# A change to a kernel

A Trainium2 kernel in Tile for eight cores. Each change is traced through the code before it is run; then its result is given, and at the end why.

## The inputs

From the reference program:

~~~python
kernel_name = 'mk_flamingo_gated_d1_seqx_r4_231fa4'
~~~

The reference program's inputs, by name, type and shape, before any split over the cores:

~~~text
x: bfloat16 [8, 512, 256]
ctx_1024: bfloat16 [8, 512, 256]
g_xattn: bfloat16 [1]
g_ffn: bfloat16 [1]
L0_xattn_Wq: bfloat16 [256, 256]
L0_xattn_Wkv: bfloat16 [256, 512]
L0_xattn_Wout: bfloat16 [256, 256]
L0_xattn_bout: bfloat16 [256]
L0_ffn_w_red: bfloat16 [256, 16]
L0_ffn_wg: bfloat16 [8, 16]
L0_ffn_w1: bfloat16 [8, 256, 1024]
L0_ffn_b1: bfloat16 [8, 1024]
L0_ffn_w2: bfloat16 [8, 1024, 256]
L0_ffn_b2: bfloat16 [8, 256]
~~~

## The kernel

This version passes the check below. Parts that the changes do not touch are left out, as marked.

~~~python
import concourse.bass as bass
import concourse.tile as tile
from concourse import mybir
from concourse.libnrt import PhysicalAddress
from concourse.replica_groups import get_dma_mask_from_physical, logical_to_physical_core_id
F32 = mybir.dt.float32
BF = mybir.dt.bfloat16
F16 = mybir.dt.float16
I32 = mybir.dt.int32
ALU = mybir.AluOpType
ACTF = mybir.ActivationFunctionType
AX = mybir.AxisListType
ENG = mybir.EngineType
GROUP = [list(range(8))]
K = 4
SAFE = 75.0
class Model:
    def __init__(self):
        self.clk = dict.fromkeys("TVGS", 0.0)
        self.dep, self.key = 0.0, "T"
        self.cols = 0.0
        self.free = [0.0] * 3
        self.held = []
class Meter:
    def __init__(self, model, key, engine, cost):
        self.model, self.key, self.engine, self.cost = model, key, engine, cost
    def __getattr__(self, name):
# ... lines 28 to 30 left out
        def metered(*a, **k):
            m = self.model
            wait = 0.0 if m.key == self.key else 0.07
            m.clk[self.key] = max(m.clk[self.key], m.dep + wait) + self.cost(name, a, k)
            m.dep, m.key = m.clk[self.key], self.key
            if name == "matmul":
                m.cols += free_size(k["rhs"]) * k["lhsT"].shape[0] / 128
            return call(*a, **k)
        return metered
class Task:
    def __init__(self, model, gen):
        self.model, self.gen = model, gen
        self.dep, self.key, self.held, self.done = model.clk["T"], "T", [], False
        self.eng = next(gen)
    def step(self):
# ... lines 46 to 52 left out
        if self.eng[0] != "T" or self.done:
            m.free += [m.dep] * len(self.held)
            self.held.clear()
        self.eng = nxt
        m.held = []
def free_size(ap):
    if not hasattr(ap, "shape"):
        return 64
    n = 1
    for d in ap.shape[1:]:
        n *= d
    return n
def dve_us(name, a, k):
    ops = [x for x in [*a, *k.values()] if hasattr(x, "shape")]
    wide = any(x.dtype in (F32, I32) for x in ops if free_size(x) > 1)
    return 0.07 + max((free_size(x) for x in ops), default=64) / (960 if wide else 3840 if name == "tensor_copy" else 1920)
def pool_us(name, a, k):
    n = free_size(k.get("out", a[0] if a else None))
    return 0.2 + n * (0.16 if k.get("op") == ALU.pow else 0.0008)
def pe_us(name, a, k):
    rhs = k.get("rhs", a[1] if len(a) > 1 else None)
    n = free_size(k.get("rhs", a[0] if a else None))
    return max(0.13, 4 * n / 1950) if rhs.dtype == F32 else max(0.027, n / 1950 + 0.003)
def act_us(name, a, k):
    return 0.18 + free_size(a[0]) / 1400
def input_shard_spec():
    b = (("core_a", "core_b", "hbm"), None, None)
    return {"x": b, "ctx_1024": b}
def kernel(tc, ins, outs):
    nc = tc.nc
    M = Model()
    V, S, G, T = Meter(M, "V", nc.vector, dve_us), Meter(M, "S", nc.scalar, act_us), Meter(M, "G", nc.gpsimd, pool_us), Meter(M, "T", nc.tensor, pe_us)
# ... lines 85 to 87 left out
    with ExitStack() as st:
        man = st.enter_context(ExitStack())
        man.enter_context(tc.manual_schedule(engines={ENG.PE, ENG.Activation, ENG.DVE, ENG.Pool}))
        cst = st.enter_context(tc.tile_pool(name="cst", bufs=1))
        wk = st.enter_context(tc.tile_pool(name="wk", bufs=1))
        psx = st.enter_context(ExitStack())
        ps = psx.enter_context(tc.tile_pool(name="ps", bufs=2, space=bass.MemoryType.PSUM))
        def big(name, dt=F32, shape=(128, 2, 512)):
            return ps.tile(list(shape), dt, name=name, tag="big", bufs=2)
        def one(name, dt=F32, shape=(128, 512)):
            if M.free:
                M.dep = max(M.dep, min(M.free))
                M.free.remove(min(M.free))
                M.held.append(name)
            return ps.tile(list(shape), dt, name=name, tag="one", bufs=3)
        x_sb = cst.tile([128, 4, 256], BF, name="x_sb")
        c_sb = cst.tile([128, 4, 256], BF, name="c_sb")
        wkv = cst.tile([128, 2, 512], BF, name="wkv")
        wq = cst.tile([128, 2, 256], BF, name="wq")
        wo = cst.tile([128, 2, 256], BF, name="wo")
        wred = cst.tile([128, 2, 16], BF, name="wred")
        wg = cst.tile([8, 16], BF, name="wg")
        bb = cst.tile([128, 128], BF, name="bb")
        bo = cst.tile([128, 256], BF, name="bo")
        gx = cst.tile([128, 2], BF, name="gx")
        w1 = cst.tile([128, 8, 2, 1024], BF, name="w1")
        w2 = cst.tile([128, 8, 8, 256], BF, name="w2")
        wkv_d = ins["L0_xattn_Wkv"][:, :].rearrange("(k p) f -> p k f", p=128)
        nc.sync.dma_start(out=x_sb[:, 0:1], in_=x_d[:, 0:1])
        nc.scalar.dma_start(out=c_sb[:, 0:1], in_=c_d[:, 0:1])
        nc.sync.dma_start(out=wq[:], in_=ins["L0_xattn_Wq"][:, :].rearrange("(k p) f -> p k f", p=128))
        nc.scalar.dma_start(out=wkv[:, :, 0:256], in_=wkv_d[:, :, 0:256])
        nc.sync.dma_start(out=c_sb[:, 1:4], in_=c_d[:, 1:4])
        nc.sync.dma_start(out=x_sb[:, 1:4], in_=x_d[:, 1:4])
        nc.sync.dma_start(out=wkv[:, :, 256:512], in_=wkv_d[:, :, 256:512])
        zz = wk.tile([128, 512], BF, name="zz")
        V.memset(zz[:], 0.0)
        idb = cst.tile([128, 128], BF, name="idb")
        V.memset(idb[:], 1.0)
        G.affine_select(out=idb[:], in_=idb[:], pattern=[[-1, 128]], compare_op=ALU.is_equal, fill=0.0, base=0, channel_multiplier=1)
        mhalf = cst.tile([128, 4], F32, name="mhalf")
        V.memset(mhalf[:], -0.5)
        warm = wk.tile([128, 1], F32, name="warm")
        S.activation(warm[:], mhalf[:, 0:1], ACTF.Exp)
        hm = cst.tile([128, 8], BF, name="hm")
        V.memset(hm[:], 1.0)
        G.affine_select(out=hm[:], in_=hm[:], pattern=[[-16, 8]], compare_op=ALU.is_ge, fill=0.0, base=0, channel_multiplier=1)
        G.affine_select(out=hm[:], in_=hm[:], pattern=[[16, 8]], compare_op=ALU.is_ge, fill=0.0, base=15, channel_multiplier=-1)
        hme = cst.tile([128, 8, 128], BF, name="hme")
        V.tensor_copy(hme[:], hm[:].unsqueeze(2).to_broadcast([128, 8, 128]))
        vaug = cst.tile([128, 8, 16, 17], BF, name="vaug")
        V.memset(vaug[:, :, :, 16:17], 1.0)
        every = cst.tile([128, 8, 4, 256], BF, name="every")
        cc = st.enter_context(tc.collective(replica_groups=GROUP, shared_outs=[every[:]], sems=14))
        cT = cst.tile([128, 2, 512], BF, name="cT")
        xT = cst.tile([128, 2, 512], BF, name="xT")
        xn = cst.tile([128, 4, 256], BF, name="xn")
        kT = cst.tile([128, 2, 1024], BF, name="kT")
        qT = cst.tile([128, 2, 512], BF, name="qT")
        QE = {}
        mv4 = wk.tile([128, 4, 2], F32, name="mv4")
        st4 = wk.tile([128, 4, 6], F32, name="st4")
        rs4 = wk.tile([128, 4], F32, name="rs4")
        def ln1_stats(a, b):
            for j in range(a, b):
                V.bn_stats(out=st4[:, j], in_=x_sb[:, j])
        def ln1_rstd(a, b):
            for j in range(a, b):
                V.bn_aggr(out=mv4[:, j], in_=st4[:, j])
            V.tensor_scalar(out=rs4[:, a:b], in0=mv4[:, a:b, 1], scalar1=1e-5, scalar2=None, op0=ALU.add)
            G.tensor_tensor(out=rs4[:, a:b], in0=rs4[:, a:b], in1=mhalf[:, a:b], op=ALU.pow)
        def ln1_norm(a, b):
            for j in range(a, b):
                V.tensor_scalar(out=xn[:, j], in0=x_sb[:, j], scalar1=mv4[:, j, 0:1], scalar2=rs4[:, j:j + 1], op0=ALU.subtract, op1=ALU.mult)
        def ln1_T(a, b):
            yield "T"
            n = 128 * (b - a)
            p = one("ptx", BF, (128, 2, n))
            for j in range(a, b):
                for k in range(2):
                    T.transpose(p[:, k, 128 * (j - a):128 * (j - a) + 128], xn[:, j, 128 * k:128 * k + 128], idb[:])
            yield "V"
            V.tensor_copy(xT[:, :, 128 * a:128 * b], p[:])
        def proj(dst, w, col, src, eng):
            yield "T"
            n = src.shape[-1]
            p = one("pp")
            for k in range(2):
                T.matmul(p[:, 0:n], lhsT=w[:, k, col:col + 128], rhs=src[:, k], start=k == 0, stop=k == 1)
            yield "V"
            if eng is S:
                S.copy(dst, p[:, 0:n])
            else:
                V.tensor_copy(dst, p[:, 0:n])
        def vproj(src, base, j0, m):
            yield "T"
            p = one("pv")
            for jj in range(m):
                for k in range(2):
                    T.matmul(p[:, 256 * jj:256 * jj + 256], lhsT=src[:, k, 128 * (j0 + jj):128 * (j0 + jj) + 128], rhs=wkv[:, k, 256:512],
                             start=jj == 0 and k == 0, stop=k == 1, skip_group_check=True)
            yield "V"
            have_v.update(range(base, base + m))
            V.tensor_copy(vaug[:, base:base + m, :, 0:16], p[:, 0:256 * m].rearrange("p (a h d) -> p a h d", a=m, h=16))
        def expand(t):
            QE[t] = cst.tile([128, 2, 8, 128], BF, name="QE", tag="QE", bufs=2)
            for hf, h, n in [(0, 0, 4), (0, 4, 4), (1, 0, 8)] if t == 0 else [(0, 0, 8), (1, 0, 8)]:
                yield "V"
                V.tensor_tensor(
                    out=QE[t][:, hf, h:h + n],
                    in0=qT[:, hf, 128 * t:128 * t + 128].unsqueeze(1).to_broadcast([128, n, 128]),
                    in1=hme[:, h:h + n],
                    op=ALU.mult,
                )
        def now(gen):
            for _ in gen:
                pass
        def busy(n):
            pf = big("pf")
            for i in range(n):
                T.matmul(pf[:, 0], lhsT=zz[:, 0:128], rhs=zz[:], start=True, stop=True)
        busy(6)
        p0 = one("p0", BF, (128, 2, 128))
        for k in range(2):
            T.transpose(p0[:, k], c_sb[:, 0, 128 * k:128 * k + 128], idb[:])
        ln1_stats(0, 1)
        ln1_rstd(0, 1)
        S.copy(cT[:, :, 0:128], p0[:])
        busy(1)
        pk = one("pk", F32, (128, 2, 128))
        for hf in range(2):
            for k in range(2):
                T.matmul(pk[:, hf], lhsT=wkv[:, k, 128 * hf:128 * hf + 128], rhs=cT[:, k, 0:128], start=hf + k == 0, stop=k == 1, skip_group_check=True)
        S.copy(kT[:, :, 0:128], pk[:])
        ln1_norm(0, 1)
        xp = ln1_T(0, 1)
# ... lines 224 to 227 left out
        for k in range(2):
            for j in range(1, 4):
                T.transpose(pts[k][:, 128 * j:128 * j + 128], c_sb[:, j, 128 * k:128 * k + 128], idb[:])
        qp = [proj(qT[:, hf, 0:128], wq, 128 * hf, xT[:, :, 0:128], S if hf else V) for hf in range(2)]
        for g in qp + qp:
            next(g)
        S.copy(cT[:, 0, 128:512], pts[0][:, 128:512])
        V.tensor_copy(cT[:, 1, 128:512], pts[1][:, 128:512])
        now(qp[0])
# ... lines 237 to 239 left out
        def context_rest():
            yield from proj(kT[:, 1, 128:512], wkv, 128, cT[:, :, 128:512], V)
            have_k.update((1, 2, 3))
            yield from vproj(cT, 0, 0, 2)
            for hf in range(2):
                yield from proj(kT[:, hf, 512:640], wkv, 128 * hf, xT[:, :, 0:128], V)
            have_k.add(4)
            yield from vproj(cT, 2, 2, 2)
            yield from vproj(xT, 4, 0, 1)
# ... lines 249 to 261 left out
        def x_kv():
            for hf in range(2):
                yield from proj(kT[:, hf, 640:1024], wkv, 128 * hf, xT[:, :, 128:512], V)
            have_k.update((5, 6, 7))
            yield from vproj(xT, 5, 1, 1)
            yield from vproj(xT, 6, 2, 2)
        have_k, have_v = {0}, set()
        nc.sync.dma_start(out=wred[:], in_=ins["L0_ffn_w_red"][:, :].rearrange("(k p) f -> p k f", p=128))
        nc.sync.dma_start(out=wg[:], in_=ins["L0_ffn_wg"][:, :])
        nc.sync.dma_start(out=gx[:, 0:1], in_=ins["g_xattn"][:].partition_broadcast(128))
        nc.sync.dma_start(out=gx[:, 1:2], in_=ins["g_ffn"][:].partition_broadcast(128))
        nc.sync.dma_start(out=bo[:], in_=ins["L0_xattn_bout"][:].partition_broadcast(128))
        nc.sync.dma_start(out=wo[:], in_=ins["L0_xattn_Wout"][:, :].rearrange("(k p) f -> p k f", p=128))
        G.memset(bb[:], 0.0)
        nc.sync.dma_start(out=bb[0:64, :], in_=ins["L0_ffn_b1"][:, :].rearrange("e (f p) -> (e f) p", p=128))
        nc.sync.dma_start(out=bb[64:80, :], in_=ins["L0_ffn_b2"][:, :].rearrange("e (d p) -> (e d) p", p=128))
        for e in range(8):
            nc.sync.dma_start(out=w1[:, e], in_=ins["L0_ffn_w1"][e].rearrange("(k p) f -> p k f", p=128))
            nc.sync.dma_start(out=w2[:, e], in_=ins["L0_ffn_w2"][e].rearrange("(k p) f -> p k f", p=128))
        XA = cst.tile([128, 2, 768], BF, name="XA")
        XB = cst.tile([128, 2, 256], BF, name="XB")
        YRs = [cst.tile([128, 2, 512], BF, name=f"YR{i}")[:] for i in range(2)] + [c_sb[:].rearrange("p (k a) b -> p k (a b)", k=2)]
        YBs = [cst.tile([128, 2, 128], BF, name=f"YB{i}") for i in range(2)]
        idf = cst.tile([128, 128], F32, name="idf")
        idh = cst.tile([128, 128], F16, name="idh")
        ones = cst.tile([128, 128], BF, name="ones")
        ut = cst.tile([128, 128], BF, name="ut")
        iota = cst.tile([128, 384], F16, name="iota")
        pid4 = cst.tile([128, 4], F32, name="pid4")
        io8 = cst.tile([128, 8], F32, name="io8")
        ec = cst.tile([128, 8], F32, name="ec")
        AS = cst.tile([128, 4, 2, 256], BF, name="AS")
        def constants():
            yield "V"
            V.tensor_copy(idh[:], idb[:])
            yield "G"
            G.memset(idf[:], 1.0)
# ... lines 299 to 318 left out
        def bound():
            sq = wk.tile([128, 4096], BF, name="sq", tag="hT", bufs=2)
# ... lines 321 to 339 left out
            mx2 = wk.tile([128, 2], F32, name="mx2")
# ... lines 341 to 347 left out
            mxa = wk.tile([1, 2], F32, name="mxa")
            V.reduce_max(out=mxa[:], in_=pm[0:1, 0:256].rearrange("p (a b) -> p a b", a=2), axis=AX.X)
            fl = wk.tile([1, 1], F32, name="fl")
            V.tensor_tensor(out=fl[:], in0=mxa[:, 0:1], in1=mxa[:, 1:2], op=ALU.mult)
            flag = wk.tile([1, 1], I32, name="flag")
            V.tensor_scalar(out=flag[:], in0=fl[:], scalar1=(SAFE * 4.0) ** 2, scalar2=None, op0=ALU.is_gt)
            flag_box.append(flag)
        tg = wk.tile([128, 2], F32, name="tg")
        S.activation(tg[:], gx[:], ACTF.Tanh)
        x1 = cst.tile([128, 4, 256], F32, name="x1")
        gc = cst.tile([128, 2, 9], F32, name="gc")
        gcs = cst.tile([128, 2, 2, 9], BF, name="gcs")
        wgo = cst.tile([128, 2, 2, 9], BF, name="wgo")
        base9 = cst.tile([128, 4, 9], F32, name="base9")
        def gating_weights():
            yield "V"
            tbo = wk.tile([128, 256], F32, name="tbo")
# ... lines 365 to 370 left out
            csum = wk.tile([128, 16], F32, name="csum")
            V.tensor_scalar(out=csum[:], in0=pc[:, 0:16], scalar1=1.0 / 256, scalar2=None, op0=ALU.mult)
            wrc = wk.tile([128, 2, 16], F32, name="wrc")
            V.tensor_tensor(out=wrc[:], in0=wred[:], in1=csum[:].unsqueeze(1).to_broadcast([128, 2, 16]), op=ALU.subtract)
            wgf = wk.tile([8, 16], F32, name="wgf")
            wsq = wk.tile([8, 16], F32, name="wsq")
            wss = wk.tile([8, 1], F32, name="wss")
            half8 = wk.tile([8, 1], F32, name="half8")
# ... lines 379 to 394 left out
            wgT = wk.tile([16, 384], F32, name="wgT")
# ... lines 396 to 414 left out
            woT = wk.tile([128, 2, 256], BF, name="woT")
            V.tensor_copy(woT[:], pwo[:, 0:2])
            boT = wk.tile([128, 2, 128], BF, name="boT")
# ... lines 418 to 427 left out
            wgo_f = wk.tile([128, 2, 9], F32, name="wgo_f")
# ... lines 429 to 431 left out
            xr = wk.tile([128, 4, 2, 128], BF, name="xr", tag="hT", bufs=2)
# ... lines 433 to 450 left out
            bb9 = wk.tile([128, 9], F32, name="bb9")
# ... lines 452 to 456 left out
        xn2 = cst.tile([128, 4, 256], BF, name="xn2")
        ol = cst.tile([128, 4, 16], BF, name="ol")
        sc = cst.tile([128, 4], F32, name="sc")
        mis = ps.tile([128, 64, 8], F32, name="mis", tag="mis", bufs=1)
        XR = [cst.tile([128, 2, 512], BF, name=f"XR{e}") for e in range(8)]
        XRB = [cst.tile([128, 2, 128], BF, name=f"XRB{e}") for e in range(K)]
        YT = cst.tile([128, 2, 768], BF, name="YT")
        YTB = cst.tile([128, 2, 256], BF, name="YTB")
        permT = cst.tile([128, 3, 384], BF, name="permT")
        permTB = cst.tile([128, 128], BF, name="permTB")
        cA = cst.tile([1, 24], I32, name="cA")
        cB = cst.tile([1, 24], I32, name="cB")
# ... lines 469 to 473 left out
        es = cst.tile([128, 4, 8], F32, name="es")
        def load_regs(src, engines, lo, hi):
            _, v = nc.values_load_multi_w_load_instructions(src, engines=engines, min_val=lo, max_val=hi, skip_runtime_bounds_check_because=why)
            return list(v)
        nA = cst.tile([1, 8], F32, name="nA")
        posA = cst.tile([128, 3], F32, name="posA")
        posh = cst.tile([128, 3], F16, name="posh")
        def slots():
            below = wk.tile([128, 8], F32, name="below")
            V.tensor_copy(below[:], mis[:, 5])
            t = wk.tile([128, 3, 8], F32, name="slot")
            V.tensor_tensor(out=t[:], in0=mis[:, 0:3], in1=below[:].unsqueeze(1).to_broadcast([128, 3, 8]), op=ALU.add)
            V.tensor_tensor(out=t[:], in0=t[:], in1=ol[:, 0:3, 0:8], op=ALU.mult)
            V.reduce_sum(out=posA[:], in_=t[:], axis=AX.X)
            V.tensor_copy(posh[:], posA[:])
        def post_a(qt, po, a, b):
            n = b - a
            rc = wk.tile([128, 16, 1], F32, name="rc", tag="rc", bufs=2)
            V.reciprocal(out=rc[:, 0:n], in_=po[:, a:b, 16:17])
            V.tensor_tensor(out=AS[:, qt, 0].rearrange("p (h d) -> p h d", h=16)[:, a:b], in0=po[:, a:b, 0:16],
                            in1=rc[:, 0:n].to_broadcast([128, n, 16]), op=ALU.mult)
        stats = {}
        def odds(a, b):
            for qt in range(a, b):
                yield "V"
                lg, m8, rs = stats[qt]
                ld = wk.tile([128, 8], F32, name="ld", tag="ld", bufs=2)
                V.tensor_scalar(out=ld[:], in0=lg[:, 0:8], scalar1=m8[:, 0:1], scalar2=rs[:], op0=ALU.subtract, op1=ALU.mult)
                yield "G"
                G.tensor_tensor(out=es[:, qt], in0=ec[:], in1=ld[:], op=ALU.pow)
        def score(a, b):
            V.reduce_sum(out=sc[:, a:b], in_=es[:, a:b], axis=AX.X)
            V.reciprocal(out=sc[:, a:b], in_=sc[:, a:b])
            V.tensor_scalar(out=sc[:, a:b], in0=sc[:, a:b], scalar1=tg[:, 1:2], scalar2=None, op0=ALU.mult)
        def way_back():
            pbs = wk.tile([128, 384], F16, name="pbs")
            yield "V"
            V.tensor_copy(pbs[:], mis[:, 8:56].rearrange("p a b -> p (a b)"))
            for s in range(3):
                yield "V"
                V.tensor_scalar(out=permT[:, s], in0=pbs[:], scalar1=pid4[:, s:s + 1], scalar2=None, op0=ALU.is_equal)
            yield "T"
            p = one("ptb", BF, (128, 128))
            T.transpose(p[:], box["permB"][:], idb[:])
            yield "V"
            V.tensor_copy(permTB[:], p[:])
        def post_b(qt, box):
# ... lines 521 to 526 left out
            aT = wk.tile([128, 2, 128], BF, name="aT", tag="aT", bufs=2)
# ... lines 528 to 539 left out
            lg = wk.tile([128, 9], F32, name="lg", tag="lg", bufs=4)
            V.tensor_tensor(out=lg[:], in0=pl[:, 0:9], in1=base9[:, qt], op=ALU.add)
            m8 = wk.tile([128, 8], F32, name="m8", tag="m8", bufs=4)
            V.max(out=m8[:], in_=lg[:, 0:8])
            V.scalar_tensor_tensor(out=x1[:, qt], in0=pw2[:, 0:256], scalar=tg[:, 0:1], in1=x1[:, qt], op0=ALU.mult, op1=ALU.add)
            ix = wk.tile([128, 8], mybir.dt.uint32, name="ix", tag="ix", bufs=2)
            V.max_index(out=ix[:], in_max=m8[:], in_values=lg[:, 0:8])
            st6 = wk.tile([128, 6], F32, name="st6", tag="st6", bufs=2)
            V.bn_stats(out=st6[:], in_=x1[:, qt])
            ixf = wk.tile([128, 1], F32, name="ixf", tag="ixf", bufs=2)
            if qt == 3:
                below_k = wk.tile([128, 1], F32, name="below_k")
# ... lines 552 to 555 left out
            mv = wk.tile([128, 2], F32, name="mv", tag="mv", bufs=2)
            V.bn_aggr(out=mv[:], in_=st6[:])
            rs = wk.tile([128, 1], F32, name="rs", tag="rs", bufs=4)
# ... lines 559 to 576 left out
            if qt == 3:
                pos3 = wk.tile([128, 1], F32, name="pos3")
                junk = wk.tile([128, 8], F32, name="junk")
                V.scalar_tensor_tensor(out=junk[:], in0=prt[:, 0], scalar=1.0, in1=ol[:, 3, 0:8], op0=ALU.mult, op1=ALU.mult, accum_out=pos3[:])
                permB = wk.tile([128, 128], BF, name="permB")
                V.tensor_scalar(out=permB[:], in0=iota[:, 0:128], scalar1=pos3[:], scalar2=None, op0=ALU.is_equal)
            V.tensor_scalar(out=xn2[:, qt], in0=x1[:, qt], scalar1=mv[:, 0:1], scalar2=rs[:], op0=ALU.subtract, op1=ALU.mult)
            if qt == 3:
                both = wk.tile([1, 8], F32, name="both")
# ... lines 586 to 589 left out
            if qt == 2:
# ... lines 591 to 596 left out
                permA = cst.tile([128, 3, 384], BF, name="permA")
# ... lines 598 to 611 left out
                box["stA"], box["nA"] = v[0:8], v[8:16]
                box["stP"] = load_regs(cA[0:1, 0:8], (ENG.Pool,), 0, 384)
                for e in range(8):
                    if e % 2 == 0 and e:
                        yield "V"
                    V.tensor_copy(XR[e][:, :, 0:384], XA[:, :, bass.ds(box["stA"][e], 384)])
            if qt == 3:
                yield "T"
                p = one("pgatB", F32, (128, 2, 128))
                for k in range(2):
                    T.matmul(p[:, k], lhsT=xn2[:, 3, 128 * k:128 * k + 128], rhs=permB[:], start=k == 0, stop=True, skip_group_check=True)
                yield "S"
                S.copy(XB[:, :, 0:128], p[:])
                box["permB"] = permB
                yield "V"
                box["stB"] = load_regs(cB[0:1, 0:8], (ENG.DVE,), 0, 128)
                for e in range(K, 8):
                    V.tensor_copy(XR[e][:, :, bass.ds(box["nA"][e], 128)], XB[:, :, bass.ds(box["stB"][e - K], 128)])
                for e in range(K):
                    if e % 2 == 0:
                        yield "V"
                    V.tensor_copy(XRB[e][:], XB[:, :, bass.ds(box["stB"][e + 8 - K], 128)])
        def move(n, first, again):
            if not again:
                T.move_shape(tr[first:first + 4], [[(1, i)] for i in n])
                S.move_shape(ar[first:first + 4], [[(1, i), (512, 2)] for i in n])
                yield
                T.move_shape(tb[first:first + 4], [[(0, i)] for i in n])
                V.move_shape(vr[first:first + 4], [[(1, i)] for i in n])
            else:
                T.move_shape(tm, [[(1, i), (128, 4)] for i in n])
                yield
# ... lines 644 to 648 left out
        def extents_A():
            n = load_regs(cA[0:1, 16:16 + K], (ENG.PE, ENG.Activation, ENG.DVE), 1, 384)
            yield from move(n, 0, False)
        def extents_B():
            n = load_regs(cB[0:1, 16 - K:24 - K], (ENG.PE, ENG.Activation, ENG.DVE), 1, 512)
            yield
            yield from move(n[K:], K, False)
            yield
            yield from move(n[0:K], 0, True)
        def warm_up(n):
            for _ in range(n):
                T.matmul(mis[:, 8:64, :], lhsT=zz[:, 0:128], rhs=zz[:, 0:448], start=False, stop=True, skip_group_check=True)
        units = []
        for qt in range(4):
            kts = [0, 1, 2, 3, 4] if qt == 0 else [0, 4 + qt, 1, 2, 3] + [4 + i for i in range(qt)]
            for kt in kts:
                for hf in range(2):
                    units.append((qt, kt, hf, kt == kts[0] and hf == 0, kt == kts[-1] and hf == 1))
        prs, pos_ps, box, ready, exp_end = {}, {}, {}, {}, {}
        LAG = 3
        M.clk = {"T": 0.0, "V": 0.6, "G": 0.3, "S": 0.0}
        M.free = [0.0] * 3
        tasks = []
        def add(gen, front=False, dep=0.0):
            t = Task(M, gen)
            t.dep, t.urgent = max(t.dep, dep), front
            tasks.insert(0, t) if front else tasks.append(t)
            return t
        def run(t):
            t.step()
            if t.done:
                tasks.remove(t)
        def finish_task(t):
            while not t.done:
                run(t)
        def diag(u):
            return u < len(units) and units[u][1] == 4 + units[u][0]
        def fits(t, u):
            c, end = M.clk, exp_end[min(u, len(units) - 1)]
            if t.eng[0] == "T":
                need = int(t.eng[1:] or 1)
                free = sorted(M.free)
                return (t.dep <= c["T"] + (0.2 if t.urgent else -0.15) and c["T"] <= end - 0.55 and len(free) >= need and (not need or free[need - 1] <= c["T"] + 0.03))
            if t.eng == "V":
                return t.dep <= max(c["V"], c["T"]) + 0.3 and c["V"] <= end + (1.0 if t.urgent else 0.2)
            return t.dep <= max(c["G"], c["T"]) + 0.3 and c["G"] <= end + (-0.6 if not t.urgent and (diag(u + 1) or diag(u + 2)) else 0.3)
        def side(u):
            again = True
            while again:
                again = False
                for t in list(tasks):
                    if fits(t, u):
                        run(t)
                        again = True
                        break
        ctx_task = add(context_rest(), True)
        x_task = None
        con_task = add(constants())
        gat = bnd = kv_task = None
        filled = False
        exps, posts = {}, {}
        waiting = []
        for u in range(len(units) + LAG):
            M.cols = 0.0
            if u < len(units):
                qt, kt, hf, first, last = units[u]
                if first and qt in exps:
                    finish_task(exps[qt])
                while kt not in have_k:
                    run(ctx_task if kt < 5 else kv_task)
                sp = big("sp", F32, (128, 8, 128))
                M.dep, M.key = exp_end.get(u - 2, 0.0), "S"
                for q4 in range(2):
                    T.matmul(sp[:, 4 * q4:4 * q4 + 4, :], lhsT=kT[:, hf, 128 * kt:128 * kt + 128], rhs=QE[qt][:, hf, 4 * q4:4 * q4 + 4], start=True, stop=True)
                pr = prs[u] = wk.tile([128, 8, 128], BF, name="pr", tag="pr", bufs=5)
# ... lines 724 to 727 left out
                ready[u] = M.dep
                if u == len(units) - 1:
                    S.activation(warm[:], pr[:, 0, 0:1], ACTF.Gelu)
                    finish_task(posts[2])
                    now(extents_A())
            v = u - LAG
            if v >= 0:
                qt, kt, hf, first, last = units[v]
                if first:
                    M.dep, M.key, M.held = 0.0, "T", []
                    pos_ps[qt] = one("po", F32, (128, 16, 17))
                while kt not in have_v:
                    run(ctx_task if kt < 5 else kv_task)
                po = pos_ps[qt]
                pr = prs.pop(v)
                M.dep, M.key = ready[v], "S"
                for h in range(8):
                    T.matmul(po[:, 8 * hf + h, :], lhsT=pr[:, h, :], rhs=vaug[:, kt, 8 * hf + h, :], start=first and h == 0,
                             stop=last, skip_group_check=True)
                if last:
                    post_a(qt, po, 0, 16)
                    M.free.append(M.dep)
                    waiting.append((qt, M.dep))
            if u == 2:
                x_task = exps[1] = add(x_rest())
                x_task.urgent = True
            if kv_task is None and x_task and x_task.done:
                kv_task = add(x_kv(), True)
            if u == 9:
                finish_task(con_task)
                gat = add(gating_weights())
                bnd = add(bound())
                exps[2] = add(expand(2))
            if u == 23:
                exps[3] = add(expand(3), True)
            if "slow" not in box and bnd is not None and bnd.done and gat.done and (bnd.dep + 0.3 <= M.clk["T"] or u > 34):
                free = list(M.free)
                flreg = nc.values_load(flag_box[0][0:1, 0:1], min_val=0, max_val=1)
                slow_path(tc, flreg, qT, hm, kT, vaug, AS, idb, wk, one)
                M.free = free
                box["slow"] = flreg
                for k in M.clk:
                    M.clk[k] = max(M.clk["T"], M.clk[k]) + 1.0
            if 2 in stats and "odds" not in box:
                box["odds"] = add(odds(0, 3))
            if "slow" in box:
                for q, d in waiting:
                    posts[q] = add(post_b(q, box), q > 1, d)
                waiting.clear()
            side(u)
            if u < len(units) - 1:
                t = exp_end[u] - exp_end.get(u - 1, exp_end[u] - 1)
                if M.cols < 870 * t and M.clk["T"] < exp_end[u] - 0.5:
                    n = min(448, int(870 * t - M.cols) // 8 * 8 + 8)
                    M.dep = 0.0
                    T.matmul(mis[:, 8:8 + n // 8, :], lhsT=zz[:, 0:128], rhs=zz[:, 0:n], start=not filled, stop=True, skip_group_check=True)
                    filled = True
        M.clk["S"] = M.clk["T"] = max(M.clk.values())
        M.clk["S"] += 1.2
        gel = [0.0, 0.0]
        hTs, yps, hps = {}, {}, {}
        def sel(c, n):
            return idb[:, c:c + n].unsqueeze(2).to_broadcast([128, n, 512 // n])
        def upA(e, f2):
            if f2 == 0:
                hTs[e] = wk.tile([128, 8, 512], BF, name="hT", tag="hT", bufs=2)
            m = 384 if e < K else 512
            hp = big("hp")
            M.dep, M.key = gel[-2], "S"
            for ff in range(2):
                ft = 2 * f2 + ff
                o = hp[:, ff, 0:m].shape_from_register(tr[e])
                T.matmul(o, lhsT=bb[:], rhs=idb[:, 8 * e + ft:8 * e + ft + 1].to_broadcast([128, m]).shape_from_register(tb[e]), start=True, stop=False)
                for k in range(2):
                    T.matmul(o, lhsT=w1[:, e, k, 128 * ft:128 * ft + 128],
                             rhs=XR[e][:, k, 0:m].shape_from_register(tr[e]), start=False, stop=k == 1)
            S.activation(hTs[e][:, 2 * f2:2 * f2 + 2, 0:m].shape_from_register(ar[e]), hp[:, :, 0:m].shape_from_register(ar[e]), ACTF.Gelu)
            gel.append(M.clk["S"])
        def downA(e, f2):
            d = f2 // 2
            m = 384 if e < K else 512
            M.dep, M.held = 0.0, []
            if f2 % 2 == 0:
                yps[e, d] = one("yp")
            yp = yps[e, d]
            o = yp[:, 0:m].shape_from_register(tr[e])
            if f2 % 2 == 0:
                c = 64 + 2 * e + d
                T.matmul(o, lhsT=bb[:], rhs=idb[:, c:c + 1].to_broadcast([128, m]).shape_from_register(tb[e]), start=True, stop=False)
            for ft in range(4 * (f2 % 2), 4 * (f2 % 2) + 4):
                T.matmul(o, lhsT=w2[:, e, ft, 128 * d:128 * d + 128], rhs=hTs[e][:, ft, 0:m].shape_from_register(tr[e]), start=False, stop=ft == 7)
            if f2 % 2:
                V.tensor_copy(YRs[e % 3][:, d, 0:m].shape_from_register(vr[e]), yp[:, 0:m].shape_from_register(vr[e]))
                M.free.append(M.dep)
            if f2 == 3:
                (G if e < 6 else V).tensor_copy(YT[:, :, bass.ds(box["stP" if e < 6 else "stA"][e], 384)], YRs[e % 3][:, :, 0:384])
                box["endA"] = M.dep
                if e >= K:
                    V.tensor_copy(YTB[:, :, bass.ds(box["stB"][e - K], 128)], YRs[e % 3][:, :, bass.ds(box["nA"][e], 128)])
        def upB(e, f2):
            if f2 == 0:
                hTs[e] = wk.tile([128, 8, 128], BF, name="hTB", tag="hTB", bufs=2)
                hps[e] = big("hpB", F32, (128, 8, 128))
                M.dep, M.key = gel[-2], "S"
            hp = hps[e]
            if f2 % 2 == 0:
                T.matmul(hp[:, 2 * f2:2 * f2 + 4].shape_from_register(tm[e]), lhsT=bb[:], rhs=sel(8 * e + 2 * f2, 4).shape_from_register(tbB[e]),
                         start=True, stop=False, skip_group_check=True)
            for ft in range(2 * f2, 2 * f2 + 2):
                for k in range(2):
                    T.matmul(hp[:, ft].shape_from_register(tB[e]), lhsT=w1[:, e, k, 128 * ft:128 * ft + 128],
                             rhs=XRB[e][:, k].shape_from_register(tB[e]), start=False, stop=k == 1, skip_group_check=True)
            if f2 == 3:
                S.activation(hTs[e][:].shape_from_register(aB[e]), hp[:].shape_from_register(aB[e]), ACTF.Gelu)
                gel.append(M.clk["S"])
        def downB(e, f2):
            d = f2 // 2
            M.dep, M.held = 0.0, []
            if f2 == 0:
                yps[e] = one("ypB", F32, (128, 4, 128))
            yp = yps[e]
            if f2 == 0:
                T.matmul(yp[:].shape_from_register(tm[e]), lhsT=bb[:], rhs=sel(64 + 2 * e, 4).shape_from_register(tbB[e]),
                         start=True, stop=False, skip_group_check=True)
            for ft in range(4 * (f2 % 2), 4 * (f2 % 2) + 4):
                T.matmul(yp[:, d].shape_from_register(tB[e]), lhsT=w2[:, e, ft, 128 * d:128 * d + 128], rhs=hTs[e][:, ft, :].shape_from_register(tB[e]),
                         start=False, stop=ft == 7, skip_group_check=True)
            if f2 == 3:
                V.tensor_copy(YBs[e % 2][:].shape_from_register(vB[e]), yp[:, 0:2].shape_from_register(vB[e]))
                M.free.append(M.dep)
                V.tensor_copy(YTB[:, :, bass.ds(box["stB"][e + 8 - K], 128)], YBs[e % 2][:])
        Y = cst.tile([128, 4, 256], BF, name="Y")
        ob = cst.tile([128, 4, 256], BF, name="ob")
        out_v = outs[0].rearrange("r (j p) d -> p j r d", p=128)
        def send(h, engines, a, b):
            for arm in tc.SwitchCoreId(engines, n=256):
                rank = arm.logical % 8
                chip = arm.logical - rank
                phys = [logical_to_physical_core_id(chip + i, arm.node_id_4) for i in range(8)]
                masks = [get_dma_mask_from_physical(phys[i], phys[0]) for i in range(8)]
                if rank:
                    dst = PhysicalAddress.from_phys(phys[0], node_id=arm.node_id_4)
                    cc.remote_dma(every[:, rank, a:b], ob[:, a:b], remote_sem=cc.sems[7 * h + rank - 1],
                                  pid=dst.pnc, routing_id=dst.rid, dma_engine_mask=masks[rank])
                else:
                    if h == 0:
                        cc.wait_entry_barrier(synchronizes=[every[:]])
                    nc.sync.dma_start(out=out_v[:, a:b, 0], in_=ob[:, a:b])
                    for i in range(1, 8):
                        got = every[:, i, a:b]
                        cc.wait_inc(cc.sems[7 * h + i - 1], masks[i].bit_count(), acquire=[got])
                        queues = [nc.sync, nc.gpsimd, nc.scalar][:len(engines)]
                        queues[i % len(queues)].dma_start(out=out_v[:, a:b, i], in_=got)
        def turn(j, src, q, eng):
            p = one("pyt", BF, (128, 256))
            for d in range(2):
                T.transpose(p[:, 128 * d:128 * d + 128], src[:, d, 128 * q:128 * q + 128], idb[:])
            if eng is S:
                S.copy(Y[:, j], p[:])
            else:
                V.tensor_copy(Y[:, j], p[:])
        def place(j, perm, js):
            pz = one("pz")
            for q in js:
                T.matmul(pz[:, 0:256], lhsT=perm[q - js[0]], rhs=Y[:, q], start=q == js[0], stop=q == js[-1])
            V.scalar_tensor_tensor(out=ob[:, j], in0=pz[:, 0:256], scalar=sc[:, j:j + 1], in1=x1[:, j], op0=ALU.mult, op1=ALU.add)
        def ready_now(t):
            c = M.clk
            if t.eng[0] == "T":
                need = int(t.eng[1:] or 1)
                free = sorted(M.free)
                return t.dep <= c["T"] - 0.2 and len(free) >= need and (not need or free[need - 1] <= c["T"] + 0.03)
            return t.dep <= max(c[t.eng], c["T"]) + 0.3 and c[t.eng] <= c["T"] + 1.0
        def between():
            again = True
            while again:
                again = False
                for t in list(tasks):
                    if ready_now(t):
                        run(t)
                        again = True
                        break
        items = [(upA, downA, e) for e in range(8)] + [(upB, downB, e) for e in range(K)]
        last = len(items) - 1
        upA(0, 0)
        upA(0, 1)
        warm_up(1)
        run(posts[3])
        for k in range(3):
            T.matmul(mis[:, 8 + 16 * k:24 + 16 * k, :], lhsT=posh[:, k:k + 1].to_broadcast([128, 128]), rhs=idh[:], start=k == 0, stop=True, skip_group_check=True)
        run(posts[3])
        upA(0, 2)
# ... lines 920 to 923 left out
        for i in range(8):
# ... lines 925 to 929 left out
            if i == K:
                add(odds(3, 4))
                add(way_back())
            for f2 in range(4):
                (upA if i < 7 else upB)((i + 1) % 8, f2)
                downA(i, f2)
                if shapes is None and "permB" in box:
                    shapes = extents_B()
                if shapes is not None and (i >= K or i < K - 1) and i < 7:
                    next(shapes, None)
                between()
            if i == 6:
                score(0, 4)
        for t in list(tasks):
            finish_task(t)
        for f2 in range(4):
            upB(1, f2)
        for f2 in range(4):
            downB(0, f2)
        for q in range(3):
            turn(q, YT, q, S if q == 1 else V)
        for f2 in range(4):
            upB(2, f2)
        for j in range(3):
            place(j, [permT[:, q, 128 * j:128 * j + 128] for q in range(3)], [0, 1, 2])
        send(0, [ENG.Pool, ENG.SP], 0, 3)
        for e in range(1, K):
            for f2 in range(4):
                downB(e, f2)
            if 2 < e + 2 < K:
                for f2 in range(4):
                    upB(e + 2, f2)
        turn(3, YTB, 0, V)
        place(3, [permTB[:]], [3])
        man.close()
        send(1, [ENG.Pool, ENG.SP, ENG.Activation], 3, 4)
def slow_path(tc, flreg, qT, hm, kT, vaug, AS, idb, wk, one):
    nc = tc.nc
    V, S, G, T = nc.vector, nc.scalar, nc.gpsimd, nc.tensor
    o_flat = AS[:].rearrange("p q a d -> p (q a d)")
    with tc.If(flreg, preferred_fallthrough_block=False):
        s = wk.tile([128, 2048], F32, name="slow_s", tag="hT", bufs=2)
        w = wk.tile([128, 4096], BF, name="slow_w", tag="hT", bufs=2)
        small = wk.tile([128, 4], F32, name="slow_m")
        mask, p, pT = w[:, 0:896], w[:, 1024:2048], w[:, 2048:3072]
        G.memset(mask, 0.0)
        G.affine_select(out=mask, in_=mask, pattern=[[-1, 896]], compare_op=ALU.is_ge, fill=-1e30, base=384, channel_multiplier=1)
        sp = one("slow_sp")
        pt = one("slow_pt", BF, (128, 1024))
        for hf in range(2):
            with tc.For_i(0, 8) as hh:
                with tc.For_i(0, 4) as qt:
                    V.tensor_tensor(out=w[:, 3072:3200], in0=qT[:, hf, bass.ds(qt * 128, 128)],
                                    in1=hm[:, bass.ds(hh, 1)].to_broadcast([128, 128]), op=ALU.mult)
                    for half in range(2):
                        T.matmul(sp[:], lhsT=w[:, 3072:3200],
                                 rhs=kT[:, hf, 512 * half:512 * half + 512], start=True, stop=True)
                        if half == 0:
                            V.tensor_scalar(out=s[:, 0:512], in0=sp[:], scalar1=0.25, scalar2=None, op0=ALU.mult)
                        else:
                            V.scalar_tensor_tensor(out=s[:, 512:1024], in0=sp[:], scalar=0.25, in1=w[:, bass.ds(384 - qt * 128, 512)], op0=ALU.mult, op1=ALU.add)
                    V.reduce_max(out=small[:, 0:1], in_=s[:, 0:1024], axis=AX.X)
                    V.tensor_scalar(out=small[:, 1:2], in0=small[:, 0:1], scalar1=-1.0, scalar2=None, op0=ALU.mult)
                    S.activation(p, s[:, 0:1024], ACTF.Exp, bias=small[:, 1:2], accum_out=small[:, 2:3])
                    V.reciprocal(out=small[:, 3:4], in_=small[:, 2:3])
                    for kt in range(8):
                        T.transpose(pt[:, 128 * kt:128 * kt + 128], w[:, 1024 + 128 * kt:1152 + 128 * kt], idb[:])
                    V.tensor_copy(pT, pt[:])
                    for kt in range(8):
                        T.matmul(sp[:, 0:16], lhsT=w[:, 2048 + 128 * kt:2176 + 128 * kt],
                                 rhs=vaug[:, kt].rearrange("p h d -> p (h d)")[:, bass.ds(hf * 136 + hh * 17, 16)], start=kt == 0, stop=kt == 7)
                    V.tensor_scalar(out=o_flat[:, bass.ds(256 + hf * 128 + hh * 16 + qt * 512, 16)], in0=sp[:, 0:16], scalar1=small[:, 3:4], scalar2=None, op0=ALU.mult)
~~~

## The check

Each version is built for the chip and then run in the instruction-level simulator with its race detector on. The run must end, and the outputs must be finite and agree with the reference within bounds. A version can fail by a data race, a semaphore race, a deadlock, NaN or inf, wrong values, a read of memory that it has not written, or a refusal by the build. The simulator fills memory that was never written with NaN and refuses most reads of bytes that still belong to an earlier tile. Tile gives a tile its slot at its first write; tiles of one tag take their slots in the order in which the code first writes them, while other ready work may be reordered; a deadlock over slots is found when the kernel is built. The race detector takes semaphore waits and drains, with what follows from them, as order. Queue order serves between TensorE's matmuls and transposes, except in the row-tile case below; on another engine it does not order a compute instruction's write after an earlier compute instruction's read, whatever the distance. It also counts as data races, when nothing orders them, two engines on one PSUM bank and 32-partition quadrant, reads included; two matmuls from different row tiles of one tiling mode into one bank and quadrant; and two Pool instructions in which different Q7 cores both read or both write the same 16 partitions, the cores being counted from each operand's start partition. A wait on an engine's compute instruction covers its earlier compute instructions. Most reads of SBUF or PSUM bytes last written under another tensor's name are refused, padding included.

## Change 1, to the kernel above

~~~diff
--- before.py
+++ after.py
@@ -138,7 +138,7 @@
         vaug = cst.tile([128, 8, 16, 17], BF, name="vaug")
         V.memset(vaug[:, :, :, 16:17], 1.0)
         every = cst.tile([128, 8, 4, 256], BF, name="every")
-        cc = st.enter_context(tc.collective(replica_groups=GROUP, shared_outs=[every[:]], sems=14))
+        cc = st.enter_context(tc.collective(replica_groups=GROUP, shared_outs=[every[:]], sems=21))
         cT = cst.tile([128, 2, 512], BF, name="cT")
         xT = cst.tile([128, 2, 512], BF, name="xT")
         xn = cst.tile([128, 4, 256], BF, name="xn")
@@ -780,7 +780,7 @@
                 if M.cols < 870 * t and M.clk["T"] < exp_end[u] - 0.5:
                     n = min(448, int(870 * t - M.cols) // 8 * 8 + 8)
                     M.dep = 0.0
-                    T.matmul(mis[:, 8:8 + n // 8, :], lhsT=zz[:, 0:128], rhs=zz[:, 0:n], start=not filled, stop=True, skip_group_check=True)
+                    T.matmul(mis[:, 8:8 + n // 8, :], lhsT=zz[:, 0:128], rhs=zz[:, 0:n], start=not filled and 0 not in stats, stop=True, skip_group_check=True)
                     filled = True
         M.clk["S"] = M.clk["T"] = max(M.clk.values())
         M.clk["S"] += 1.2
@@ -852,14 +852,17 @@
             for ft in range(4 * (f2 % 2), 4 * (f2 % 2) + 4):
                 T.matmul(yp[:, d].shape_from_register(tB[e]), lhsT=w2[:, e, ft, 128 * d:128 * d + 128], rhs=hTs[e][:, ft, :].shape_from_register(tB[e]),
                          start=False, stop=ft == 7, skip_group_check=True)
-            if f2 == 3:
+            if f2 == 3 and e == K - 1:
+                V.tensor_copy(YTB[:, 0, bass.ds(box["stB"][7], 128)], yp[:, 0])
+                S.copy(YTB[:, 1, bass.ds(box["stS"], 128)], yp[:, 1])
+            elif f2 == 3:
                 V.tensor_copy(YBs[e % 2][:].shape_from_register(vB[e]), yp[:, 0:2].shape_from_register(vB[e]))
                 M.free.append(M.dep)
                 V.tensor_copy(YTB[:, :, bass.ds(box["stB"][e + 8 - K], 128)], YBs[e % 2][:])
         Y = cst.tile([128, 4, 256], BF, name="Y")
         ob = cst.tile([128, 4, 256], BF, name="ob")
         out_v = outs[0].rearrange("r (j p) d -> p j r d", p=128)
-        def send(h, engines, a, b):
+        def send(h, engines, parts, queue_of):
             for arm in tc.SwitchCoreId(engines, n=256):
                 rank = arm.logical % 8
                 chip = arm.logical - rank
@@ -867,17 +870,22 @@
                 masks = [get_dma_mask_from_physical(phys[i], phys[0]) for i in range(8)]
                 if rank:
                     dst = PhysicalAddress.from_phys(phys[0], node_id=arm.node_id_4)
-                    cc.remote_dma(every[:, rank, a:b], ob[:, a:b], remote_sem=cc.sems[7 * h + rank - 1],
-                                  pid=dst.pnc, routing_id=dst.rid, dma_engine_mask=masks[rank])
+                    for n, (a, b) in enumerate(parts):
+                        cc.remote_dma(every[:, rank, a:b], ob[:, a:b], remote_sem=cc.sems[7 * (h + n) + rank - 1],
+                                      pid=dst.pnc, routing_id=dst.rid, dma_engine_mask=masks[rank])
                 else:
                     if h == 0:
                         cc.wait_entry_barrier(synchronizes=[every[:]])
-                    nc.sync.dma_start(out=out_v[:, a:b, 0], in_=ob[:, a:b])
-                    for i in range(1, 8):
-                        got = every[:, i, a:b]
-                        cc.wait_inc(cc.sems[7 * h + i - 1], masks[i].bit_count(), acquire=[got])
-                        queues = [nc.sync, nc.gpsimd, nc.scalar][:len(engines)]
-                        queues[i % len(queues)].dma_start(out=out_v[:, a:b, i], in_=got)
+                    for a, b in parts:
+                        nc.sync.dma_start(out=out_v[:, a:b, 0], in_=ob[:, a:b])
+                    for q, n, c, d in queue_of:
+                        a, b = parts[n]
+                        for i in range(c, d):
+                            cc.wait_inc(cc.sems[7 * (h + n) + i - 1], masks[i].bit_count(), acquire=[every[:, i, a:b]])
+                        if b - a > 1:
+                            q.dma_start(out=out_v[:, a:b, c], in_=every[:, c, a:b])
+                        else:
+                            q.dma_start(out=out_v[:, a, c:d], in_=every[:, c:d, a])
         def turn(j, src, q, eng):
             p = one("pyt", BF, (128, 256))
             for d in range(2):
@@ -952,17 +960,26 @@
             upB(2, f2)
         for j in range(3):
             place(j, [permT[:, q, 128 * j:128 * j + 128] for q in range(3)], [0, 1, 2])
-        send(0, [ENG.Pool, ENG.SP], 0, 3)
+        send(0, [ENG.Pool, ENG.SP], [(0, 1), (1, 3)],
+             [(nc.gpsimd, 0, 1, 4), (nc.sync, 0, 4, 8)] + [(nc.gpsimd if i % 2 else nc.sync, 1, i, i + 1) for i in range(1, 8)])
         for e in range(1, K):
+            if e == K - 1:
+                box["stS"] = load_regs(cB[0:1, 7:8], (ENG.Activation,), 0, 128)[0]
             for f2 in range(4):
                 downB(e, f2)
             if 2 < e + 2 < K:
                 for f2 in range(4):
                     upB(e + 2, f2)
-        turn(3, YTB, 0, V)
-        place(3, [permTB[:]], [3])
+        py = [one("pyt", BF, (128, 128)) for d in range(2)]
+        for d in range(2):
+            T.transpose(py[d][:], YTB[:, d, 0:128], idb[:])
+            (S.copy if d else V.tensor_copy)(Y[:, 3, 128 * d:128 * d + 128], py[d][:])
+        for d in range(2):
+            pz = one("pz")
+            T.matmul(pz[:, 0:128], lhsT=permTB[:], rhs=Y[:, 3, 128 * d:128 * d + 128], start=True, stop=True)
+            V.scalar_tensor_tensor(out=ob[:, 3, 128 * d:128 * d + 128], in0=pz[:, 0:128], scalar=sc[:, 3:4], in1=x1[:, 3, 128 * d:128 * d + 128], op0=ALU.mult, op1=ALU.add)
         man.close()
-        send(1, [ENG.Pool, ENG.SP, ENG.Activation], 3, 4)
+        send(2, [ENG.Pool, ENG.SP, ENG.Activation], [(3, 4)], [(nc.gpsimd, 0, 1, 3), (nc.scalar, 0, 3, 5), (nc.sync, 0, 5, 8)])
 def slow_path(tc, flreg, qT, hm, kT, vaug, AS, idb, wk, one):
     nc = tc.nc
     V, S, G, T = nc.vector, nc.scalar, nc.gpsimd, nc.tensor
~~~

### Trace

1. Hunks in diff order.
 - `sems=14` becomes `sems=21`.
 - The filler matmul into `mis` (one PSUM bank) gets `start=not filled and 0 not in stats`.
 - `downB`, for `e == K - 1` at `f2 == 3`: two direct copies from `yp` (tag `one`) into `YTB`, on V and S, replace the copy through `YBs`.
 - `send` takes `parts` and `queue_of`; semaphores become `7 * (h + n) + rank - 1`, and DMAs are grouped by queue.
 - The first send is split into (0,1) and (1,3). `box["stS"]` is loaded on Activation. The last `turn`/`place` becomes two column halves with tiles `pyt` and `pz`. The last send has h=2 and three queues.

2. Semaphores. `send(0, ...)` has two parts, so n=0 uses 0..6 and n=1 uses 7..13. `send(2, ...)` has one part, so it uses 14..20. The total is 21, which equals the new constant. Each semaphore has one sender, one wait and one remote DMA. The wait amount is still `masks[i].bit_count()` against `dma_engine_mask=masks[rank]`. This closes.

3. Coverage of the receiving DMAs.
 - For part 0 of `send(0)`, gpsimd takes ranks 1..3 and sync takes 4..7. `out_v[:, 0, 1:4]` is [128, 3, 256], and `every[:, 1:4, 0]` is [128, 3, 256].
 - For part 1, each i in 1..7 appears once as (i, i+1), and `b - a` is 2. `out_v[:, 1:3, c]` is [128, 2, 256], as is `every[:, c, 1:3]`.
 - For `send(2)`, the ranges 1..3, 3..5 and 5..8 cover ranks 1..7 for j=3.
 - Every row is waited for with `acquire=` before its DMA. Every queue used belongs to an engine in the list given to `SwitchCoreId`. The call `wait_entry_barrier` still runs only for h=0, which is first. This closes on the printed loop.

4. The filler flag. Could the first filler lack a needed start? If `0 not in stats`, the expression is the old one. If 0 is in `stats`, a fill with `start=False` adds or overwrites with products of `zz`, which are zero, and spares bits that other `mis` groups hold. The later use of columns 8:56 begins with `start=k == 0`, which clears the bank's bits and overwrites. The lines that fill `stats` and the first `mis` columns are in the left-out part of `post_b`, so their exact order is not visible; nothing printed is broken by the weaker start.

5. Engines in the new `downB` branch. V reads `yp[:, 0]` and S reads `yp[:, 1]`. `yp` is [128, 4, 128] F32, or 2048 bytes, so both reads touch one bank and all quadrants. Do they collide? The Trainium skill on PSUM says two engines reading one bank and quadrant collide. Tile, however, serializes same-bank accesses of two engines within one tensor. Both operands are slices of the same tile, so the pair is ordered. This closes.

6. Indices. `e + 8 - K` with e=3 and K=4 is 7, so `stB[7]` and `cB[0:1, 7:8]` are the same value, bounded 0..128. A window of 128 ends at 256 at most, the width of `YTB`. ScalarE may read PSUM and write bf16 to SBUF. The load into an Activation register precedes `downB(3, ...)` in the loop, at `if e == K - 1`. Legal.

7. The extent of the new reads. Old: `yp[:, 0:2].shape_from_register(vB[e])`. New: `yp[:, 0]` and `yp[:, 1]`, all 128 columns each. Which of these columns does this tile write?
 - The bias matmul writes `yp[:].shape_from_register(tm[e])`, and the printed part of `move` sets `tm` to `[[(1, i), (128, 4)] for i in n]`: i columns in each of four blocks of stride 128.
 - The accumulating matmuls write `yp[:, d].shape_from_register(tB[e])`. The line setting `tB` is left out, but the moving operand has the same register shape, and `hTs[e]` is itself filled by a Gelu under `aB`.
 - The i comes from `n[0:K]` in `extents_B`, loaded with minimum 1. It is the runtime extent for expert e of the tokens in the fourth block of 128.
 - The lines that compute `cB` are left out. The 128 tokens are shared among eight experts, whose starts `stB` differ, so for expert 3 i is normally far below 128.
 - With i = 16, for example, columns 0..15 and 128..143 are written, while the copies read 0..127 and 128..255.

8. What do the other columns hold? Tiles of tag `one` near the end are first written in this order: `ypB` for e=0, three `pyt`, three `pz`, then `ypB` for e=1, 2, 3. With three slots in rotation, the last `ypB` follows the third `pz`, which wrote `pz[:, 0:256]`, F32 columns 0..255. Columns i..127 and 128+i..255 therefore still hold `pz` bytes. A different slot rotation would leave another tile's bytes or an unwritten area, never this tile's. No printed memset covers `yp`.

9. Could the excess be harmless? In value, yes: expert 3 is last in the order 4..7, 0..3, so its window begins at `stB[7]` and the excess should land at `YTB` columns from 128 up. The transposes read only `YTB[:, d, 0:128]`. Wrong values are therefore not expected. But the check refuses the read itself when the bytes were last written under another tensor's name. The former path avoided this: the PSUM read was bounded by `vB`, and the full-width read was from `YBs`, an SBUF tile whose initial fill is not among the printed lines. `downA` and the Gelus also bound every PSUM read by a register.

10. The tail.
 - Two `py` tiles of (128, 128) BF are written whole by transposes, then copied whole into two halves of `Y[:, 3]`.
 - Each `pz` is written in columns 0:128 with `start=True, stop=True` and read in the same columns.
 - The four tiles pass through three slots. Each slot's readers (copies, then `scalar_tensor_tensor`) depend only on earlier instructions, so no slot cycle arises.
 - `M.free` losing one entry only changes the cost model, because `one` tests `if M.free`.
 - `ob[:, 3]` is fully written before `send(2, ...)`. This closes.

11. Weighing. Semaphores, grouped DMAs, the bank pair and slots hold. The finding is the unbounded read of `yp` in `downB(3, 3)`, met on every schedule unless expert 3's extent is 128. It comes before the last send, and its earliest effect is a refused read of an earlier tile's bytes. The remaining doubt is the left-out computation of `cB`. The forecast is a stale-tile read.

Verdict before the run: it reads memory that it has not written, or goes out of bounds (chance of passing: 9 in 100).

### Result

The version read memory that it had not written, or went out of bounds.

~~~text
concourse.bass_interp.WorkerFailure: Worker process crashed during simulation: 1 (exit code 1), 2 (exit code 1), 3 (exit code 1), 4 (exit code 1), 5 (exit code 1), 6 (exit code 1), 7 (exit code 1), 8 (exit code 1)
Worker 1 raised RuntimeError: Attempt to read data for psum tensor ypB_3649 (id: 171) accessed memory that's potentially conflicting with
- pz_2299 (line 102, id: 167)
(The other workers' errors are in this exception's `raised`, and on stderr.)
~~~

## Trying a fix

Steps 7 to 9 found this fault: the refused read is of `ypB_3649` (id 171), and the conflicting earlier tile is `pz_2299` (line 102, id 167). A repair must write every column that the two direct copies read; widening the opening bias matmul keeps both copies.

~~~diff
--- before.py
+++ after.py
@@ -848,6 +848,8 @@
             yp = yps[e]
             if f2 == 0:
-                T.matmul(yp[:].shape_from_register(tm[e]), lhsT=bb[:], rhs=sel(64 + 2 * e, 4).shape_from_register(tbB[e]),
-                         start=True, stop=False, skip_group_check=True)
+                o, r = yp[:], sel(64 + 2 * e, 4)
+                if e < K - 1:
+                    o, r = o.shape_from_register(tm[e]), r.shape_from_register(tbB[e])
+                T.matmul(o, lhsT=bb[:], rhs=r, start=True, stop=e == K - 1, skip_group_check=True)
             for ft in range(4 * (f2 % 2), 4 * (f2 % 2) + 4):
                 T.matmul(yp[:, d].shape_from_register(tB[e]), lhsT=w2[:, e, ft, 128 * d:128 * d + 128], rhs=hTs[e][:, ft, :].shape_from_register(tB[e]),
~~~

For expert 3 the bias matmul now writes all 512 columns, one full bank, so both copies read only bytes of their own tile. Later matmuls add within the runtime extent; the excess holds finite bias and likely lands in `YTB` from column 128 up, which no transpose reads. The remaining risk is a second fault hidden behind the first, in the Activation offset register, the split sends or the filler flag; none is visible in printed lines. Chance of passing: 80 in 100.

The patched version passed the check.

The pass confirms that the widened bias matmul cures the refused read; the patched version was not run on a chip. "A repair must write every column" is too strong: the `elif` branch bounds its read by `vB[e]`, and such a read is another place to mend. The patch gives up the register bound on expert 3's bias matmul. That the excess lands unread rests on left-out `cB` lines. No run tested `stop=e == K - 1` alone.

## Why change 1 failed

A read of PSUM bytes last written under another tile's name is refused, whether or not their values are used later; the rule comes from the check and the message. Before the change, `vB[e]` bounded the PSUM read and only the SBUF tile `YBs` was read at full width.

On a chip (not run) the excess would be finite. If expert 3 is last in the order, as the `stB` indexing suggests, it lands from `YTB` column 128 up, while the transposes read `0:128`. So probably only the checker objects; the `cB` lines that would settle it are left out.

The trace in hindsight. The forecast was right, by the right cause. Steps 7 and 8 decided it, and both hold. The result settles that the extent was below 128 on worker 1, whose error is the one printed; step 7 could only call that normal. Steps 7 and 9 leaned on the unprinted `cB` and `tB` lines, and the excess columns being unread remains an inference. Step 4 leaned on the unprinted filling of `stats`. The semaphores, grouped DMAs, filler flag, split tail and both direct copies stand in the patched version, so its pass supports steps 2 to 6 and, apart from its remark on `M.free`, step 10.

To carry over. When a change drops a staging copy and reads a PSUM tile directly, compare the read's width with the register-shaped extent of the matmuls that wrote it, and name the tile whose bytes fill the rest of the slot.
